# Vision tower: pixel-attention tokens, recurrent step, routed top-two experts

A Trainium2 kernel in raw Bass, and a series of changes to it. Each change is traced through the code, then its result is given.

The first block walks 64 units of 128 tokens through slots 0 to 66 on five engine programs. In slot k the engines work on unit k (`front`), k - 1 (`mid`), k - 2 (`back`), k - 3 (`end`) and on routing token tile k - 4 (`late`). SP streams pixels into three `xc` and four `xp` slots and stores the double-buffered `h2` and `tok` to `base_dram` and `rows_dram`, while the GpSimd queue scatters routed rows into per-group expert buffers. The second block runs 86 expert tiles through `turn_x`, `gelus` and `y_in`, then gathers two expert rows per token and adds them to the stored base. Explicit semaphores order the engines: steps raise counts, and readers and buffer reuses wait for counts computed from unit numbers.

## The inputs

The reference program's inputs, by name, type and shape:

~~~text
x: float32 [32, 256, 64, 64]
cls_tok: float32 [1, 1, 256]
L0_tok_ln_q_w: float32 [256]
L0_tok_ln_q_b: float32 [256]
L0_tok_Wq: float32 [256, 256]
L0_tok_ln_kv_w: float32 [256]
L0_tok_ln_kv_b: float32 [256]
L0_tok_Wkv: float32 [512, 256]
L0_tok_proj_w: float32 [256, 256]
L0_tok_proj_b: float32 [256]
L0_attn_W_ih: float32 [256, 256]
L0_attn_W_hh: float32 [256, 256]
L0_attn_b_ih: float32 [256]
L0_attn_b_hh: float32 [256]
L0_ffn_router_w: float32 [8, 256]
L0_ffn_w1: float32 [8, 256, 256]
L0_ffn_b1: float32 [8, 256]
L0_ffn_w2: float32 [8, 256, 256]
L0_ffn_b2: float32 [8, 256]
~~~

## The kernel

This version passes the check below. Parts that the changes do not touch are left out, as marked.

~~~python
from contextlib import ExitStack
import concourse.bass as bass
from concourse import mybir
P = 128
F32 = mybir.dt.float32
F16 = mybir.dt.float16
ALU = mybir.AluOpType
ACT = mybir.ActivationFunctionType
X = mybir.AxisListType.X
B, C, IMG, STRIDE = 32, 256, 64, 4
HEADS, E = 8, 8
NPIX = STRIDE * STRIDE
D = C // HEADS
CC = C // P
TOKS = (IMG // STRIDE) ** 2
UNITS = B * TOKS // P
HALVES = TOKS // P
GP = P // NPIX
G = P // GP
PIX = P * NPIX
XBUF = 4
TS = 4
SUB = TS * NPIX
SUBS = PIX // SUB
XPARTS = 4
WSC = 64.0
EPS = 1e-5
XC = 3
T_ALL = UNITS + 1
SIZES = [31, 23, 11]
GROUPS = range(len(SIZES))
FIRST = [sum(SIZES[:g]) for g in GROUPS]
WIDE = 2 * P
TILES = [(2 * P * n + E * (WIDE - 1)) // WIDE for n in SIZES]
TILES_ALL = sum(TILES)
NT, NMAX = max(TILES), max(SIZES)
RX = 2
XT, AHEAD = 8, 7
ROUND = 12582912.0
class Turn:
    width = 1
    def __init__(self, j, k):
        self.j, self.k = j, k
        self.two = k % 2
    def count(self, per, plus):
        return self.j * (self.width * per) + (self.k * per + plus)
class Unit(Turn):
    width = XBUF
    def __init__(self, j, k):
        super().__init__(j, k)
        self.x = k % XBUF
        self.c = k % XC
    def before(self, n=1):
        return Unit(self.j, self.k - n)
def wait(eng, sem, unit, per, plus):
    v = unit.count(per, plus)
    if isinstance(v, int) and v <= 0:
        return
    eng.wait_ge(sem, v)
def wait_all(eng, waits):
    values = [(sem, unit.count(per, plus)) for sem, unit, per, plus in waits]
    for _, v in values:
        eng.compute_val(v)
    for sem, v in values:
        if not isinstance(v, int) or v > 0:
            eng.wait_ge(sem, v)
def over_slots(eng, slot):
    for k in range(UNITS + 3):
        slot(eng, Unit(0, k), k < UNITS, 0 < k <= UNITS, 1 < k <= UNITS + 1, 2 < k <= UNITS + 2, k > 3)
def group_of(t):
    return [g for g in GROUPS if FIRST[g] <= t][-1]
def pieces_now(k):
    return [(g, k - FIRST[g] - SIZES[g] - 4) for g in GROUPS[:-1] if 0 <= k - FIRST[g] - SIZES[g] - 4 < 8]
def weights_now(k):
    return {UNITS - 1: [0], UNITS: [1], UNITS + 1: [2, 3]}.get(k, [])
def scatter_now(k):
    first = FIRST[0] + SIZES[0] + 4 + 8
    return [t for t in (2 * (k - first), 2 * (k - first) + 1) if 0 <= t < SIZES[0]]
def vit_tower(nc, xc_in, xp_in, cls_tok, ln_q_w, ln_q_b, wqT, ln_kv_w, ln_kv_w_col, ln_kv_b, wk, wvT, projT, proj_b,
              wihT, whhT, b_ih, b_hh, routerT, w1, b1, w2, b2, ident_in, spread_in, fold_in, pick_in, own_in, iota_in, tri_in, tile_in, before_in, out):
    base_dram = nc.dram_tensor("base_dram", [T_ALL, P, C], F32, kind="Internal").ap()
    rows_dram = nc.dram_tensor("rows_dram", [T_ALL, P, C], F32, kind="Internal").ap()
    xs_dram = [nc.dram_tensor(f"xs{g}_dram", [TILES[g] * WIDE, C], F32, kind="Internal").ap() for g in GROUPS]
    ys_dram = [nc.dram_tensor(f"ys{g}_dram", [TILES[g] * WIDE, C], F32, kind="Internal").ap() for g in GROUPS]
    ctx = ExitStack()
    with ctx:
        def sb(name, shape, dt=F32):
            return ctx.enter_context(nc.sbuf_tensor(name, shape, dt))
        def sem(name):
            return ctx.enter_context(nc.semaphore(name))
        ident = sb("ident", [P, P])
        cls_row = sb("cls_row", [B, C])
        bih_c = sb("bih_c", [P, CC])
        bhh_c = sb("bhh_c", [P, CC])
        rnn_b = sb("rnn_b", [P, CC])
        held = sb("held", [P, 1])
        half_neg = sb("half_neg", [P, G])
        b1_s = sb("b1_s", [P, E, CC])
        clsH = sb("clsH", [P, CC, B])
        xp_kept = [sb(f"xp{i}", [P, G, C]) for i in range(2)]
        xc_kept = sb("xc0", [P, CC, PIX])
        xt = [xc_kept[:, :, :].rearrange("p c (h i n) -> p c h i n", i=2, n=C)[:, i // 4, i % 4, :, :] for i in range(XT)]
        rw_s = sb("rw_s", [P, CC, E])
        tokT = sb("tokT", [P, CC, P])
        tok = [sb(f"tok{i}", [P, C]) for i in range(2)]
        ers = sb("ers", [P, 1])
# ... lines 107 to 131 left out
        def sa(name, shape, dt=F32):
            return stage_a.enter_context(nc.sbuf_tensor(name, shape, dt))
# ... lines 134 to 149 left out
        cvec = sa("cvec", [P, C])
        xc = [xc_kept] + [sa(f"xc{i}", [P, CC, PIX]) for i in range(1, XC)]
        xp = xp_kept + [sa(f"xp{i}", [P, G, C]) for i in range(2, XBUF)]
        rT = sa("rT", [P, C])
        rc = [sa(f"rc{i}", [P, C]) for i in range(XBUF)]
        qst = sa("qst", [P, 6])
        qmv = sa("qmv", [P, 2])
# ... lines 157 to 162 left out
        st = sa("st", [P, G // 2, 6])
        px_ve = sa("px_ve", [P, G])
        rs_px = sa("rs_px", [P, G])
        rs_wide = sa("rs_wide", [P, G, HEADS])
        rs_own = [sa(f"rs_own{i}", [P, G, TS]) for i in range(2)]
        rs_rep = sa("rs_rep", [P, P])
        sm = sa("sm", [P, SUBS // 4, SUB])
        sc = sa("sc", [P, GP, NPIX])
        mx = sa("mx", [P, GP])
        ex = sa("ex", [P, GP, NPIX])
        den = sa("den", [P, GP])
        rden = sa("rden", [P, GP])
        pr = sa("pr", [P, GP, NPIX])
        pd = sa("pd", [P, G, HEADS, TS])
        z_s = sa("z_s", [P, 2, 4, C])
        zT = sa("zT", [P, CC, HEADS, P])
        aT = sa("aT", [P, CC, P])
        h_s = [sa(f"h_s{i}", [P, C]) for i in range(2)]
        hst = sa("hst", [P, 6])
        hmv = sa("hmv", [P, 2])
        h_ve = sa("h_ve", [P, 1])
        h_rs = sa("h_rs", [P, 1])
        xn = sa("xn", [P, C])
        xnT = sa("xnT", [P, CC, P + 1])
        hT = [sa(f"hT{i}", [P, CC, P + 1]) for i in range(2)]
        zero = sa("zero", [P, C])
        xrow = [sa(f"xrow{i}", [P, C]) for i in range(RX)]
        pbank = [ctx.enter_context(nc.psum_tensor(f"bank{i}", [P, 512], F32)) for i in range(8)]
        FB, SB, AB, RB, BIG = pbank[0], pbank[1], pbank[2], pbank[3], pbank[4:8]
        names = """consts_in mem_set prep_pe prep_act prep_dve cls_pe cls_dve cls_pool w_ready
            rT_ps rT_done q_stat q_var q_ve_done q_rs_done rn_done rc_done rn_ps rnT_done q_ps qT_done u_ps u_done
            st_done px_ve_done px_done wide_done own_done rep_ps rep_done s_ps s_masked c_ps sc_done c_max c_sub ex_done
            p_sum p_rec p_done pt_ps pd_done z_ps z_done zt_ps zT_done a_ps aT_done pj_ps h_done h_stat h_var h_ve_done h_rs_done
            xn_done nt_ps xnT_done h_ps hT_done ht_ps h2_done clsH_done
            zero_set cls_turned e_stat e_var e_ve e_rs tok_done base_done et_ps tokT_done lg_ps lg_done
            tri_done ones_set route le_done oh_done rk_ps rk_done slots_done tab etab_done w_hi w_lo""".split()
        s = {n: sem(n) for n in names}
        xc_sem = [sem(f"xc{i}_in") for i in range(XC)]
        base_out = [sem(f"base{i}_out") for i in range(2)]
        row_out = [sem(f"row{i}_out") for i in range(2)]
        clear = [sem(f"rows{g}_clear") for g in GROUPS]
        xrow_in = [sem(f"xrow{i}_in") for i in range(RX)]
        sent = [sem(f"xrow{i}_sent") for i in range(RX)]
        w1_in, w2_in = sem("w1_in"), sem("w2_in")
        xp_sem = [sem(f"xp{i}_in") for i in range(XBUF)]
        stage = xc[2][:, :, :].rearrange("p c (h n) -> p (c h) n", n=C)
        raw_q, raw_v, sv, wk32, raw_wk = [stage[:, n * CC:(n + 1) * CC, :] for n in range(5)]
        vb_rep = stage[:, 11, :].rearrange("p (c n) -> p c n", n=P)
        vb_col, wk_sum, wk_mean = stage[:, 12, 0:CC], stage[:, 12, 8:8 + CC], stage[:, 12, 16:16 + CC]
        cst, cmv, cve, crs = [stage[0:B, 13, a:b] for a, b in ((0, 6), (8, 10), (12, 13), (16, 17))]
        cxn = stage[0:B, 14, :]
        lkv_w_row = stage[:, 15, :]
        tri32 = stage[:, 10, 0:P]
        stage_b = xc[1][:, :, :].rearrange("p c (h n) -> p (c h) n", n=C)
        projb_row = stage_b[:, 0, :]
        avg = stage_b[:, 1, 0:P]
        w1_in_s = xc[1][:, :, :].rearrange("p c n -> p (c n)").rearrange("p (e c n) -> p e c n", e=E, c=CC)
        w2_in_s = xc[2][:, :, :].rearrange("p c n -> p (c n)").rearrange("p (e c n) -> p e c n", e=E, c=CC)
        NCONST = 25
        tokens = ExitStack()
        block = tokens.enter_context(nc.Block())
        def unit_number(eng, u, ahead=0):
            n = u.j * XBUF + (u.k + ahead)
            return n if isinstance(n, int) else eng.snap(n, min_val=0, max_val=UNITS - 1)
        def wait_xc(eng, u):
            eng.wait_ge(xc_sem[u.c], XPARTS * 16 * (u.k // XC + 1))
        def wait_xp(eng, u):
            eng.wait_ge(xp_sem[u.x], XPARTS * (u.j * 16 + (u.k // XBUF + 1) * 16))
        given = []
        def in_turn(sp, landed, count):
            if given:
                sp.wait_ge(*given[-1])
            given.append((landed, 16 * XPARTS * count))
        def load_xc(sp, i, n):
            in_turn(sp, xc_sem[i], n // XC + 1)
            for q in range(XPARTS):
                c, h = q // 2, q % 2 * (PIX // 2)
                sp.dma_start(xc[i][:, c, h:h + PIX // 2], xc_in[n, :, c, h:h + PIX // 2]).then_inc(xc_sem[i], 16)
        def load_xp(sp, i, n):
            in_turn(sp, xp_sem[i], n // XBUF + 1)
            for q in range(XPARTS):
                g = slice(q * G // XPARTS, (q + 1) * G // XPARTS)
                sp.dma_start(xp[i][:, g, :], xp_in[n, :, g, :]).then_inc(xp_sem[i], 16)
        def route_stats(dve, t):
            dve.wait_ge(s["h2_done"], t + 1)
            dve.bn_stats(est[:, :], h2[t % 2][:, :]).then_inc(s["e_stat"], 1)
            dve.wait_ge(s["e_stat"], t + 1)
            dve.memset(held[:, :], 0.0)
            dve.bn_aggr(emv[:, :], est[:, :]).then_inc(s["e_var"], 1)
            dve.wait_ge(s["e_var"], t + 1)
            dve.tensor_scalar(eve[:, :], emv[:, 1:2], EPS, None, ALU.add).then_inc(s["e_ve"], 1)
        def route_norm(dve, t):
            dve.wait_ge(s["e_rs"], t + 1)
            if t >= 2:
                dve.wait_ge(s["base_done"], t - 1)
                dve.wait_ge(row_out[t % 2], 16 * (t // 2))
                dve.wait_ge(s["et_ps"], t - 1)
            dve.tensor_scalar(tok[t % 2][:, :], h2[t % 2][:, :], emv[:, 0:1], ers[:, 0:1], ALU.subtract,
                              ALU.mult).then_inc(s["tok_done"], 1)
        def cls_out(dve, bank):
            dve.wait_ge(s["cls_turned"], 1)
            dve.wait_ge(base_out[0], 16 * UNITS // 2)
            dve.tensor_tensor(h2[0][0:B, :], bank[0:B, 0:C], cls_row[:, :], ALU.add).then_inc(s["h2_done"], 1)
        def route_scale(pool, t):
            pool.wait_ge(s["e_ve"], t + 1)
            pool.tensor_tensor(ers[:, :], eve[:, :], half_neg[:, 0:1], ALU.pow).then_inc(s["e_rs"], 1)
        def route_base(pool, t):
            pool.wait_ge(s["tok_done"], t + 1)
            pool.tensor_tensor(h2[t % 2][:, :], h2[t % 2][:, :], tok[t % 2][:, :], ALU.add).then_inc(s["base_done"], 1)
        def turn_tok(pe, t, bank):
            pe.wait_ge(s["tok_done"], t + 1)
            if t == UNITS - 1:
                pe.wait_ge(s["h2_done"], T_ALL)
            if t + 4 >= UNITS:
                pe.wait_ge(s["lg_done"], t)
            if t + 4 < UNITS:
                pe.wait_ge(s["qT_done"], 2 * (t + 5))
            for c in range(CC):
                last = pe.transpose(bank[:, c * P:(c + 1) * P], tok[t % 2][:, c * P:(c + 1) * P], ident[:, :])
            last.then_inc(s["et_ps"], 1)
        def logits(pe, t, bank):
            pe.wait_ge(s["tokT_done"], t + 1)
            for c in range(CC):
                last = pe.matmul(bank[:, 256:256 + E], tokT[:, c, :], rw_s[:, c, :], start=(c == 0), stop=(c == CC - 1))
            last.then_inc(s["lg_ps"], 1)
        def turn_cls(pe, bank):
            pe.wait_ge(s["clsH_done"], B)
            pe.wait_ge(s["h2_done"], UNITS)
            for c in range(CC):
                last = pe.transpose(bank[0:B, c * P:(c + 1) * P], clsH[:, c, :], ident[:, :])
            last.then_inc(s["cls_turned"], 1)
        def route_turned(act, t, bank):
            act.wait_ge(s["et_ps"], t + 1)
            act.wait_ge(s["lg_ps"], t)
            act.activation(tokT[:, :, :].rearrange("p c t -> p (c t)"), bank[:, 0:C], ACT.Copy).then_inc(s["tokT_done"], 1)
        def route_logits(act, t, bank):
            act.wait_ge(s["lg_ps"], t + 1)
            act.activation(lg_all[:, t, :], bank[:, 256:256 + E], ACT.Copy).then_inc(s["lg_done"], 1)
        def keep_base(sp, t):
            sp.wait_ge(s["base_done"], t + 1)
            sp.dma_start(base_dram[t], h2[t % 2][:, :]).then_inc(base_out[t % 2], 16)
        def keep_row(sp, t):
            sp.wait_ge(s["tok_done"], t + 1)
            sp.dma_start(rows_dram[t], tok[t % 2][:, :]).then_inc(row_out[t % 2], 16)
        x_in = xp_sem + xc_sem + [sem(f"x{i}_in") for i in range(XT - XBUF - XC)]
        x_before = [XPARTS * 16 * len(range(i, UNITS, XBUF)) for i in range(XBUF)]
        x_before += [XPARTS * 16 * len(range(i, UNITS, XC)) for i in range(XC)] + [0] * (XT - XBUF - XC)
        def load_tile(sp, g, j, k):
            src = xs_dram[g][j * WIDE:(j + 1) * WIDE, :].rearrange("(p i) c -> p i c", i=2)
            sp.dma_start(xt[k % XT], src).then_inc(x_in[k % XT], 16)
        def row_ready(eng, t):
            for p in range(2):
                eng.wait_ge(row_out[p], 16 * len(range(p, FIRST[group_of(t)] + SIZES[group_of(t)], 2)))
        def load_row(sp, t, xrow=xrow, xrow_in=xrow_in, sent=sent, first=0):
            i, n = (t - first) % len(xrow), (t - first) // len(xrow)
            if n > 0:
                sp.wait_ge(sent[i], 32 * n)
            row_ready(sp, t)
            sp.dma_start(xrow[i][:, :], rows_dram[t]).then_inc(xrow_in[i], 16)
        def scatter(pool, t, xrow=xrow, xrow_in=xrow_in, sent=sent, first=0):
            g = group_of(t)
            i, q = (t - first) % len(xrow), (t - first) // len(xrow)
            n = B if t == UNITS else P
            pool.wait_ge(s["slots_done"], g + 1)
            pool.wait_ge(clear[g], 16 * ((2 * TILES[g] + 2) // 3))
            pool.wait_ge(xrow_in[i], 16 * (q + 1))
            for k in range(2):
                pool.indirect_dma_start(xs_dram[g], bass.IndirectOffsetOnAxis(ap=slot_u[k][0:n, t:t + 1], axis=0),
                                        xrow[i][0:n, :], None).then_inc(sent[i], 16)
        def chain_views(g):
            n = SIZES[g]
            S = {k: chain_s[:, i, 0:n * E].rearrange("p (t e) -> p t e", e=E)
                 for i, k in enumerate("ls le pb eq cand oh1 oh2".split())}
            S["p2"], S["rk"] = S["ls"], S["le"]
            T = {k: v[:, 0:n] for k, v in tiny.items()}
            return n, S, T
        def route_exp(act, g):
            n, S, T = chain_views(g)
            act.wait_ge(s["route"], ROUTE * g + 2)
            act.activation(S["le"], S["ls"], ACT.Exp).then_inc(s["le_done"], 1)
        def route_ranks(pe, g, bank):
            n = SIZES[g]
# ... lines 345 to 371 left out
            def where(i, oh):
                step(dve.tensor_reduce(T[i], S["cand"], X, ALU.min))
                step(dve.tensor_tensor(S[oh], io, over(T[i]), ALU.is_equal))
# ... lines 375 to 420 left out
        PARTS = [0, 2, 8, 14, 19, 21, 27, 33, 33]
        ROUTE = PARTS[-1]
        def experts_of(dve, g):
            n = TILES[g]
            ge = chain_s[:, 0:3, :].rearrange("p a n -> p (a n)")[:, 0:n * E].rearrange("p (t e) -> p t e", e=E)
            dve.tensor_tensor(cnt["upto"][:, :], cnt["off"][:, :], cnt["kf"][:, :], ALU.add).then_inc(s["tab"], 1)
            dve.wait_ge(s["tab"], 4 * g + 1)
            dve.tensor_tensor(ge, tile_no[:, 0:n].unsqueeze(2).to_broadcast([P, n, E]),
                              cnt["upto"][:, :].unsqueeze(1).to_broadcast([P, n, E]), ALU.is_ge).then_inc(s["tab"], 1)
            dve.wait_ge(s["tab"], 4 * g + 2)
            dve.tensor_reduce(ef[:, 0:n], ge, X, ALU.add).then_inc(s["tab"], 1)
            dve.wait_ge(s["tab"], 4 * g + 3)
            dve.tensor_scalar(ec[:, 0:n], ef[:, 0:n], E - 1.0, None, ALU.min).then_inc(s["tab"], 1)
            dve.wait_ge(s["tab"], 4 * g + 4)
            dve.tensor_copy(etab[g][:, :], ec[:, 0:n]).then_inc(s["etab_done"], 1)
        @block.sync
        def _(sp):
            row_of = lambda a, n: a.partition_broadcast(n)
            loads = [(ident[:, :], ident_in), (spread[:, :], spread_in), (fold[:, :], fold_in),
                     (pick[:, :], pick_in), (own[:, :], own_in),
                     (lq_w[:, :], ln_q_w), (lq_b[:, :], ln_q_b),
                     (lkv_w[:, :], ln_kv_w_col), (lkv_b[:, :], ln_kv_b),
                     (bih_c[:, :], b_ih), (bhh_c[:, :], b_hh),
                     (projb_row, row_of(proj_b, P)), (lkv_w_row, row_of(ln_kv_w, P)),
                     (cls_row[:, :], row_of(cls_tok, B)),
                     (raw_q, wqT.rearrange("(c p) n -> p c n", p=P)),
                     (raw_v, wvT.rearrange("(c p) n -> p c n", p=P)),
                     (raw_wk, wk.rearrange("(m p) n -> p m n", p=P)),
                     (pj_s[:, :, :], projT.rearrange("(c p) n -> p c n", p=P)),
                     (ih_s[:, :, :], wihT.rearrange("(c p) n -> p c n", p=P)),
                     (hh_s[:, :, :], whhT.rearrange("(c p) n -> p c n", p=P)),
                     (rw_s[:, :, :], routerT.rearrange("(c p) e -> p c e", p=P)),
                     (iota8[:, :], iota_in), (tri32, tri_in), (tile_no[:, :], tile_in[:, 0:NT]),
                     (before8[:, :, :], before_in.rearrange("p (a b) -> p a b", b=E))]
            assert len(loads) == NCONST
            for dst, src in loads:
                sp.dma_start(dst, src).then_inc(s["consts_in"], 16)
            sp.dma_start(b1_s[:, :, :], b1.rearrange("p (e c) -> p e c", e=E)).then_inc(s["consts_in"], 16)
            load_xp(sp, 0, 0)
            load_xc(sp, 0, 0)
            load_xp(sp, 1, 1)
            sp.wait_ge(s["w_ready"], 2)
            load_xc(sp, 1, 1)
            load_xp(sp, 2, 2)
            load_xc(sp, 2, 2)
            load_xp(sp, 3, 3)
            pieces = [(g, q, min(q + 3, 2 * TILES[g])) for g in GROUPS for q in range(0, 2 * TILES[g], 3)]
            sp.wait_ge(s["zero_set"], 1)
            def clear_rows(sp, n):
                g, q, e = pieces[n]
                sp.dma_start(xs_dram[g][q * P:e * P, :].rearrange("(k p) r -> p k r", p=P),
                             zero[:, :].unsqueeze(1).to_broadcast([P, e - q, C])).then_inc(clear[g], 16)
            def slot(sp, u, front, mid, back, end, late):
                v, t = u.before(), u.k - 4
                if mid and 0 <= u.k - 2 < len(pieces):
                    clear_rows(sp, u.k - 2)
                for q in scatter_now(u.k):
                    load_row(sp, q)
                if mid and v.k + XC < UNITS:
                    wait(sp, s["s_ps"], v, 1, 1)
                    load_xc(sp, v.c, v.k + XC)
                if u.k == UNITS - 1:
                    sp.wait_ge(s["s_ps"], UNITS - 2)
                    for e in range(E):
                        sp.dma_start(w1_in_s[:, e, :, :], w1[e].rearrange("(c p) n -> p c n", p=P)).then_inc(w1_in, 16)
                if u.k == UNITS:
                    sp.wait_ge(s["s_ps"], UNITS - 1)
                    for e in range(E):
                        sp.dma_start(w2_in_s[:, e, :, :], w2[e].rearrange("(c p) n -> p c n", p=P)).then_inc(w2_in, 16)
                if late:
                    keep_base(sp, t)
                    keep_row(sp, t)
                if mid and v.k + XBUF < UNITS:
                    wait(sp, s["z_ps"], v, 2, 2)
                    load_xp(sp, v.x, v.k + XBUF)
                if u.k == UNITS + 2:
                    sp.wait_ge(s["s_ps"], UNITS)
                    for q in range(RX):
                        sp.wait_ge(sent[q], 32 * len(range(q, SIZES[0], RX)))
                    for k in range(AHEAD):
                        load_tile(sp, 0, k, k)
            over_slots(sp, slot)
        @block.gpsimd
        def _(pool):
            pool.memset(zero[:, :], 0.0).then_inc(s["zero_set"], 1)
            pool.memset(ones16[:, :], 1.0).then_inc(s["ones_set"], 1)
            pool.memset(avg, 1.0 / C).then_inc(s["mem_set"], 1)
            pool.memset(half_neg[:, :], -0.5).then_inc(s["mem_set"], 1)
            for i in range(2):
                pool.memset(hT[i][:, :, :], 0.0).then_inc(s["mem_set"], 1)
            pool.memset(xnT[:, :, :], 0.0).then_inc(s["mem_set"], 1)
            pool.memset(ones[:, :], 1.0).then_inc(s["mem_set"], 1)
            pool.wait_ge(s["mem_set"], 6)
            pool.wait_ge(s["cls_dve"], 3)
            pool.tensor_tensor(crs, cve, half_neg[0:B, 0:1], ALU.pow).then_inc(s["cls_pool"], 1)
            def mean_scale(pool, u):
                wait(pool, s["q_ve_done"], u, 1, 1)
                pool.tensor_tensor(q_rs[:, :], q_ve[:, :], half_neg[:, 0:1], ALU.pow).then_inc(s["q_rs_done"], 1)
            def mean_base(pool, u):
                wait(pool, s["rT_done"], u, 1, 1)
                if isinstance(u.j, int) and u.j * XBUF + u.k == 0:
                    pool.wait_ge(s["w_ready"], 2)
                wait(pool, s["h_done"], u, 1, -3)
                pool.tensor_tensor(rc[u.x][:, :], rT[:, :], cvec[:, :], ALU.add).then_inc(s["rc_done"], 1)
            def pixel_scale(pool, u):
                wait(pool, s["px_ve_done"], u, 1, 1)
                wait(pool, s["own_done"], u, 1, 0)
                wait(pool, s["wide_done"], u, 1, 0)
                pool.tensor_tensor(rs_px[:, :], px_ve[:, :], half_neg[:, :], ALU.pow).then_inc(s["px_done"], 1)
                wait(pool, s["px_done"], u, 1, 1)
                wait(pool, s["rep_ps"], u, 1, 0)
                pool.tensor_tensor(rs_wide[:, :, :], rs_px[:, :].unsqueeze(2).to_broadcast([P, G, HEADS]),
                                   ones[:, :].unsqueeze(1).to_broadcast([P, G, HEADS]), ALU.mult).then_inc(s["wide_done"], 1)
                wait(pool, s["pd_done"], u, 1, -1)
                pool.tensor_tensor(rs_own[u.two][:, :, :], rs_px[:, :].unsqueeze(2).to_broadcast([P, G, TS]),
                                   own[:, :].unsqueeze(1).to_broadcast([P, G, TS]), ALU.mult).then_inc(s["own_done"], 1)
            def token_scale(pool, w):
                wait(pool, s["h_ve_done"], w, 1, 1)
                pool.tensor_tensor(h_rs[:, :], h_ve[:, :], half_neg[:, 0:1], ALU.pow).then_inc(s["h_rs_done"], 1)
            def keep_cls(pool, z):
                wait(pool, s["hT_done"], z, 2, 2)
                b = z.j * HALVES + z.k // HALVES
                pool.tensor_copy(clsH[:, :, bass.ds(b, 1)], hT[0][:, :, P:P + 1]).then_inc(s["clsH_done"], 1)
            def slot(pool, u, front, mid, back, end, late):
                w, z = u.before(2), u.before(3)
                if front:
                    mean_scale(pool, u)
                    mean_base(pool, u)
                if late:
                    route_scale(pool, u.k - 4)
                if front:
                    pixel_scale(pool, u)
                if back:
                    token_scale(pool, w)
                if end and z.two == 0:
                    keep_cls(pool, z)
                if late:
                    route_base(pool, u.k - 4)
                for t in scatter_now(u.k):
                    scatter(pool, t)
            over_slots(pool, slot)
        @block.scalar
        def _(act):
            act.wait_ge(s["consts_in"], 16 * (NCONST + 1))
            act.wait_ge(s["mem_set"], 6)
            for m in range(CC):
                act.activation(rnn_b[:, m:m + 1], bih_c[:, m:m + 1], ACT.Identity, bias=bhh_c[:, m:m + 1]).then_inc(s["prep_act"], 1)
            act.wait_ge(s["prep_pe"], 2)
            act.activation(vb_col, FB[:, 0:CC], ACT.Copy).then_inc(s["prep_act"], 1)
            act.activation(qb_col[:, :], FB[:, 8:8 + CC], ACT.Copy).then_inc(s["prep_act"], 1)
# ... lines 571 to 578 left out
            def rn_out(act, u):
                wait(act, s["rn_ps"], u, 1, 1)
                act.activation(rnT[:, :, :].rearrange("p c t -> p (c t)"), FB[:, 0:C], ACT.Copy).then_inc(s["rnT_done"], 1)
# ... lines 582 to 596 left out
            def exps(act, v):
                wait(act, s["c_sub"], v, 1, 1)
                act.activation(ex[:, :, :], sc[:, :, :], ACT.Exp).then_inc(s["ex_done"], 1)
# ... lines 600 to 627 left out
            def weights_high(act, k):
# ... lines 629 to 635 left out
                for e in range(k % 2 * 4, k % 2 * 4 + 4):
                    act.activation(dst[:, e, :, :], src[:, e, :, :], ACT.Copy, scale=WSC).then_inc(s["w_hi"], 1)
            def slot(act, u, front, mid, back, end, late):
                v, w, z = u.before(), u.before(2), u.before(3)
                if front:
# ... lines 641 to 658 left out
                if front:
                    u_out(act, u)
                if late:
                    route_turned(act, u.k - 4, FB)
                if end:
                    hidden(act, z)
                if late:
                    route_logits(act, u.k - 4, FB)
                if mid:
# ... lines 668 to 681 left out
        def _(pe):
# ... lines 683 to 825 left out
            def turn_h(pe, z):
# ... lines 827 to 829 left out
                last.then_inc(s["ht_ps"], 1)
            def slot(pe, u, front, mid, back, end, late):
                v, w, z = u.before(), u.before(2), u.before(3)
                if front:
# ... lines 834 to 857 left out
                if mid:
                    turn_p(pe, v)
                if late:
                    turn_tok(pe, u.k - 4, FB)
                if end:
# ... lines 863 to 866 left out
                if end:
                    turn_h(pe, z)
                if late:
                    logits(pe, u.k - 4, FB)
                for g, part in pieces_now(u.k):
# ... lines 872 to 881 left out
        def _(dve):
# ... lines 883 to 946 left out
            def total(dve, v):
                wait(dve, s["ex_done"], v, 1, 1)
                dve.tensor_reduce(den[:, :], ex[:, :, :], X, ALU.add).then_inc(s["p_sum"], 1)
# ... lines 950 to 985 left out
            def weights_low(dve, k):
                src, hi, lo = (w1_in_s, w1h, w1l) if k < 2 else (w2_in_s, w2h, w2l)
                for e in range(k % 2 * 4, k % 2 * 4 + 4):
                    dve.wait_ge(s["w_hi"], 4 * k + e % 4 + 1)
                    dve.scalar_tensor_tensor(lo[:, e, :, :], src[:, e, :, :], WSC, hi[:, e, :, :], ALU.mult,
                                             ALU.subtract).then_inc(s["w_lo"], 1)
            def slot(dve, u, front, mid, back, end, late):
                v, w, z = u.before(), u.before(2), u.before(3)
                if front:
# ... lines 995 to 997 left out
                    mean_norm(dve, u)
                if late:
                    route_stats(dve, u.k - 4)
                if mid:
                    unmask(dve, v)
                if end:
                    token_norm(dve, z)
                if late:
                    route_norm(dve, u.k - 4)
                if front:
# ... lines 1008 to 1031 left out
        N = TILES_ALL
        BEFORE = [sum(TILES[:g]) for g in GROUPS]
# ... lines 1034 to 1059 left out
        def tile_of(k):
            g = [g for g in GROUPS if BEFORE[g] <= k][-1]
            return g, k - BEFORE[g]
        def rows_of(t):
            return B if t == UNITS else P
        ready, final_step = [0.0], {}
        for t in range(T_ALL):
            ready.append(max(ready[-1] + 0.82, BEFORE[group_of(t)] + TILES[group_of(t)] + 3.5))
            if ready[-1] < N:
                final_step[t] = int(ready[-1]) + 1
        def finals_at(k, lag):
            return [t for t, step in final_step.items() if step + lag == k]
        LATE = range(len(final_step), T_ALL)
        rest = range(SIZES[0], T_ALL)
        def piece_at(k):
            return k // 2 - 4 if k % 2 == 0 and 0 <= k // 2 - 4 < 8 else None
# ... lines 1076 to 1078 left out
        def _(sp):
            def load_x(sp, k):
                g, j = tile_of(k)
                if j == 0 and g > 0:
                    for q in range(RX2):
                        sp.wait_ge(sent2[q], 32 * len(range(q, FIRST[g] + SIZES[g] - SIZES[0], RX2)))
                if k >= XT:
                    sp.wait_ge(s["tt_ps"], k - XT + 1)
                load_tile(sp, g, j, k)
            def store_y(sp, k):
                g, j = tile_of(k)
                sp.wait_ge(s["y_done"], k + 1)
                dst = ys_dram[g][j * WIDE:(j + 1) * WIDE, :].rearrange("(p i) c -> p i c", i=2)
                sp.dma_start(dst, y_s[k % YS][:, :, :]).then_inc(y_out[k % YS], 16)
            def load_base(sp, t):
                if t >= RF:
                    sp.wait_ge(s["f_mid"], t - RF + 1)
                sp.wait_ge(base_out[t % 2], 16 * (t // 2 + 1))
                sp.dma_start(hb[t % RF][:, :], base_dram[t]).then_inc(hb_in[t % RF], 16)
            def store_out(sp, t):
                sp.wait_ge(s["f_done"], t + 1)
                dst = out[:, 0, :] if t == UNITS else out[t // HALVES, 1 + t % HALVES * P:1 + (t % HALVES + 1) * P, :]
                sp.dma_start(dst, fin[t % RF][0:rows_of(t), :]).then_inc(out_done[t % RF], 16)
            sp.dma_start(b2_rep[:, :, :], b2.partition_broadcast(P)).then_inc(b2_in, 16)
            for k in range(N + 1):
                if k + AHEAD < N:
                    load_x(sp, k + AHEAD)
                if 0 <= k - 1 < N:
                    store_y(sp, k - 1)
                if k in (3, 5):
                    keep_row(sp, UNITS - 1 + (k - 3) // 2)
                    keep_base(sp, UNITS - 1 + (k - 3) // 2)
                for t in finals_at(k, -4):
                    load_base(sp, t)
                for t in finals_at(k, 3):
                    store_out(sp, t)
            for t in sorted(t for t, step in final_step.items() if step + 3 > N):
                store_out(sp, t)
            for t in LATE:
                load_base(sp, t)
                if t - 5 in LATE:
                    store_out(sp, t - 5)
            for t in LATE[-5:]:
                store_out(sp, t)
            for q in range(RF):
                sp.wait_ge(out_done[q], out_before[q] + 16 * len(range(q, T_ALL, RF)))
        @block2.gpsimd
        def _(pool):
            def gather(pool, t):
                g = group_of(t)
                n, q = rows_of(t), t % RF
                if t == FIRST[g]:
                    for i in range(YS):
                        pool.wait_ge(y_out[i], 16 * len(range(i, BEFORE[g] + TILES[g], YS)))
                if t >= RF:
                    pool.wait_ge(s["f_done"], t - RF + 1)
                for k, y in enumerate((y1, y2)):
                    pool.indirect_dma_start(y[q][0:n, :], None, ys_dram[g],
                                            bass.IndirectOffsetOnAxis(ap=slot_u[k][0:n, t:t + 1], axis=0)).then_inc(ga_in[q], 16)
            for t in (UNITS - 1, UNITS):
                route_scale(pool, t)
                route_base(pool, t)
            ring = (xrow2, xrow2_in, sent2, SIZES[0])
            for t in rest[:RX2 - 1]:
                load_row(pool, t, *ring)
            for t in rest:
                scatter(pool, t, *ring)
                if t + RX2 - 1 in rest:
                    load_row(pool, t + RX2 - 1, *ring)
            for t in range(T_ALL):
                gather(pool, t)
        @block2.scalar
        def _(act):
            def turned(act, k):
                act.wait_ge(s["tt_ps"], k + 1)
                if k >= 3:
                    act.wait_ge(s["l1_ps"], k - 2)
                act.activation(xT[k % 3][:, 0, :, :], TT[k % 2][:, :].rearrange("p (c n) -> p c n", c=CC),
                               ACT.Copy).then_inc(s["xT_done"], 1)
            def gelus(act, k):
                g, j = tile_of(k)
                if j == 0:
                    act.wait_ge(s["etab_done"], g + 1)
                e = act.value_load(etab[g][0:1, j:j + 1], min_val=0, max_val=E - 1)
                act.wait_ge(s["l1_ps"], k + 1)
                if k >= 2:
                    act.wait_ge(s["gl_done"], k - 1)
                if k >= 3:
                    act.wait_ge(s["y_ps"], k - 2)
                for m in range(CC):
                    for dst in (g32[k % 2], gh[k % 3]):
                        act.activation(dst[:, m, :], L1[k % 3][:, m * WIDE:(m + 1) * WIDE], ACT.Gelu,
                                       bias=b1_s[:, bass.ds(e, 1), m:m + 1].rearrange("p e n -> p (e n)"),
                                       scale=1.0 / WSC).then_inc(s["g_done"], 1)
            for k in range(-4, N):
                if k + 4 < N:
                    turned(act, k + 4)
                if 0 <= k + 2 < N:
                    gelus(act, k + 2)
                if k in (2, 4):
                    route_turned(act, UNITS - 2 + k // 2, RK)
                if k in (3, 5):
                    route_logits(act, UNITS - 2 + k // 2, RK)
                if piece_at(k) == 0:
                    route_exp(act, len(SIZES) - 1)
                if piece_at(k) == 4:
                    ranks_out(act, len(SIZES) - 1, RK)
        @block2.tensor
        def _(pe):
            mm = pe.matmul
            def turn_x(pe, k):
                pe.wait_ge(x_in[k % XT], x_before[k % XT] + 16 * (k // XT + 1))
                if k >= 2:
                    pe.wait_ge(s["xl_done"], k - 1)
                for q in range(CC):
                    for i in range(2):
                        last = pe.transpose(TT[k % 2][:, (2 * q + i) * P:(2 * q + i + 1) * P],
                                            xt[k % XT][:, i, q * P:(q + 1) * P], ident[:, :])
                last.then_inc(s["tt_ps"], 1)
            def expert(pe, k):
# ... lines 1199 to 1250 left out
        def _(dve):
            def halves(dve, k):
                dve.wait_ge(s["g_done"], 4 * k + 4)
                if k >= 2:
                    dve.wait_ge(s["y_ps"], k - 1)
                dve.tensor_tensor(gl[k % 2][:, :, :], g32[k % 2][:, :, :], gh[k % 3][:, :, :],
                                  ALU.subtract).then_inc(s["gl_done"], 1)
            def low(dve, k):
                dve.wait_ge(s["xT_done"], k + 1)
                dve.tensor_tensor(xT[k % 3][:, 1, :, :], TT[k % 2][:, :].rearrange("p (c n) -> p c n", c=CC),
                                  xT[k % 3][:, 0, :, :], ALU.subtract).then_inc(s["xl_done"], 1)
            def y_in(dve, k):
                g, j = tile_of(k)
                if k == 0:
                    dve.wait_ge(b2_in, 16)
                e = dve.value_load(etab[g][0:1, j:j + 1], min_val=0, max_val=E - 1)
                dve.wait_ge(s["y_ps"], k + 1)
                if k >= YS:
                    dve.wait_ge(y_out[k % YS], 16 * (k // YS))
                dve.scalar_tensor_tensor(y_s[k % YS][:, :, :], Y[k % 2][:, :].rearrange("p (i c) -> p i c", i=2), 1.0 / WSC,
                                         b2_rep[:, bass.ds(e, 1), :].to_broadcast([P, 2, C]),
                                         ALU.mult, ALU.add).then_inc(s["y_done"], 1)
            def final(dve, t):
                n, q = rows_of(t), t % RF
                dve.wait_ge(ga_in[q], ga_before[q] + 32 * (t // RF + 1))
                dve.wait_ge(hb_in[q], 16 * (t // RF + 1))
                dve.scalar_tensor_tensor(mid[t % 2][0:n, :], y1[q][0:n, :], gate[0][0:n, t:t + 1], hb[q][0:n, :], ALU.mult,
                                         ALU.add).then_inc(s["f_mid"], 1)
                dve.wait_ge(s["f_mid"], t + 1)
                if t >= RF:
                    dve.wait_ge(out_done[q], out_before[q] + 16 * (t // RF))
                dve.scalar_tensor_tensor(fin[q][0:n, :], y2[q][0:n, :], gate[1][0:n, t:t + 1], mid[t % 2][0:n, :], ALU.mult,
                                         ALU.add).then_inc(s["f_done"], 1)
            for k in range(-4, N + 1):
                if 0 <= k - 1 < N:
                    y_in(dve, k - 1)
                if 0 <= k + 1 < N:
                    halves(dve, k + 1)
                if 0 <= k + 4 < N:
                    low(dve, k + 4)
                if k in (0, 2):
                    route_stats(dve, UNITS - 1 + k // 2)
                if k in (1, 3):
                    route_norm(dve, UNITS - 1 + k // 2)
                if k == 1:
                    cls_out(dve, RK)
                if piece_at(k) is not None:
                    route_piece(dve, len(SIZES) - 1, piece_at(k))
                for t in finals_at(k, 0):
                    final(dve, t)
            for t in LATE:
                final(dve, t)
        experts.close()
def kernel(x, cls_tok, L0_tok_ln_q_w, L0_tok_ln_q_b, L0_tok_Wq, L0_tok_ln_kv_w, L0_tok_ln_kv_b, L0_tok_Wkv,
# ... lines 1305 to 1315 left out
    def col(a):
        return np.asarray(a).reshape(C // P, P).T
    arrays = {
# ... lines 1319 to 1332 left out
        "iota_in": np.tile(np.arange(E, dtype=np.float32) - E, (P, 1)),
        "tri_in": (pix[:, None] < pix[None, :]).astype(np.float32),
        "tile_in": np.tile(np.arange(P, dtype=np.float32), (P, 1)),
        "before_in": np.tile((np.arange(E)[None, :] < np.arange(E)[:, None]).astype(np.float32).reshape(-1), (P, 1)),
# ... lines 1337 to 1339 left out
    args = [nc.dram_tensor(k, v.shape, mb.dt.from_np(v.dtype), kind="ExternalInput").ap() for k, v in arrays.items()]
    out = nc.dram_tensor("tower_out", (B, TOKS + 1, C), mb.dt.from_np(np.dtype("float32")), kind="ExternalOutput").ap()
# ... lines 1342 to 1345 left out
~~~

## The check

Each version is built for the chip and then run in the instruction-level simulator with its race detector on. The run must end, and the outputs must be finite and agree with the reference within bounds. A version can fail by a data race (a PSUM bank conflict among them), a semaphore race, a deadlock, NaN or inf, wrong values, a read of memory that it has not written, or a refusal by the build. The simulator fills memory that was never written with NaN and refuses most reads of bytes that still belong to an earlier tile.

## Change 1, to the kernel above

This one passes the check and is taken as given; some later changes start from it.

~~~diff
--- before.py
+++ after.py
@@ -228,18 +228,11 @@
             eng.wait_ge(xc_sem[u.c], XPARTS * 16 * (u.k // XC + 1))
         def wait_xp(eng, u):
             eng.wait_ge(xp_sem[u.x], XPARTS * (u.j * 16 + (u.k // XBUF + 1) * 16))
-        given = []
-        def in_turn(sp, landed, count):
-            if given:
-                sp.wait_ge(*given[-1])
-            given.append((landed, 16 * XPARTS * count))
         def load_xc(sp, i, n):
-            in_turn(sp, xc_sem[i], n // XC + 1)
             for q in range(XPARTS):
                 c, h = q // 2, q % 2 * (PIX // 2)
                 sp.dma_start(xc[i][:, c, h:h + PIX // 2], xc_in[n, :, c, h:h + PIX // 2]).then_inc(xc_sem[i], 16)
         def load_xp(sp, i, n):
-            in_turn(sp, xp_sem[i], n // XBUF + 1)
             for q in range(XPARTS):
                 g = slice(q * G // XPARTS, (q + 1) * G // XPARTS)
                 sp.dma_start(xp[i][:, g, :], xp_in[n, :, g, :]).then_inc(xp_sem[i], 16)
@@ -273,7 +266,7 @@
             pe.wait_ge(s["tok_done"], t + 1)
             if t == UNITS - 1:
                 pe.wait_ge(s["h2_done"], T_ALL)
-            if t + 4 >= UNITS:
+            if t >= UNITS - 1:
                 pe.wait_ge(s["lg_done"], t)
             if t + 4 < UNITS:
                 pe.wait_ge(s["qT_done"], 2 * (t + 5))
~~~

## Change 2, to the kernel above

~~~diff
--- before.py
+++ after.py
@@ -239,7 +239,6 @@
                 c, h = q // 2, q % 2 * (PIX // 2)
                 sp.dma_start(xc[i][:, c, h:h + PIX // 2], xc_in[n, :, c, h:h + PIX // 2]).then_inc(xc_sem[i], 16)
         def load_xp(sp, i, n):
-            in_turn(sp, xp_sem[i], n // XBUF + 1)
             for q in range(XPARTS):
                 g = slice(q * G // XPARTS, (q + 1) * G // XPARTS)
                 sp.dma_start(xp[i][:, g, :], xp_in[n, :, g, :]).then_inc(xp_sem[i], 16)
~~~

The change removes the `in_turn` call from `load_xp`, so only the `load_xc` loads wait for one another. Two things are to be checked: whether every `load_xp` into a slot of `xp` is issued after the slot's last reader, and whether each `xp_sem` count reached in `wait_xp` and `turn_x` can come only from the loads it stands for.

Unit n + 4 takes the `xp` slot of unit n. In `sync` slot k, with v = k - 1, the kept line `wait(sp, s["z_ps"], v, 2, 2)` stands ahead of `load_xp(sp, v.x, v.k + XBUF)`. `in_turn` waited only on `xc_sem` and `xp_sem` counts, which SP's own earlier loads raise, and such a landing tells nothing about a reader on another engine. The line that holds load n + 4 behind the readers of unit n is therefore the `z_ps` wait, and it still does.

A load is 4 DMAs, 64 increments. `wait_xp` for unit 9 asks `xp_sem[1]` for 192, the sum of loads 1, 5 and 9. Load 13 goes out only at `z_ps` 20, when unit 9's readers have passed that wait, so only the full sum issued meets the count. Other slots raise other semaphores.

In `turn_x` tile 0 asks for 1024 + 16, again everything issued, and tile 8 is loaded only after `tt_ps` reaches 1. The `load_xc` calls still wait in turn, each on a load already issued.

Verdict: it passes the check.

Result: the version passed the check.

## Change 3, on top of change 1

~~~diff
--- before.py
+++ after.py
@@ -35,7 +35,7 @@
 TILES_ALL = sum(TILES)
 NT, NMAX = max(TILES), max(SIZES)
 RX = 2
-XT, AHEAD = 8, 7
+XT, AHEAD = 8, 5
 ROUND = 12582912.0
 class Turn:
     width = 1
@@ -480,9 +480,6 @@
                     sp.wait_ge(s["s_ps"], UNITS - 1)
                     for e in range(E):
                         sp.dma_start(w2_in_s[:, e, :, :], w2[e].rearrange("(c p) n -> p c n", p=P)).then_inc(w2_in, 16)
-                if late:
-                    keep_base(sp, t)
-                    keep_row(sp, t)
                 if mid and v.k + XBUF < UNITS:
                     wait(sp, s["z_ps"], v, 2, 2)
                     load_xp(sp, v.x, v.k + XBUF)
@@ -492,6 +489,9 @@
                         sp.wait_ge(sent[q], 32 * len(range(q, SIZES[0], RX)))
                     for k in range(AHEAD):
                         load_tile(sp, 0, k, k)
+                if late:
+                    keep_base(sp, t)
+                    keep_row(sp, t)
             over_slots(sp, slot)
         @block.gpsimd
         def _(pool):
~~~

The change lowers `AHEAD` from 7 to 5 and moves `keep_base` and `keep_row` behind the `load_xp` and `load_tile` steps of the `sync` slot. Two things are to be checked: whether the waits now ahead of `keep_base` and `keep_row` can be met without their stores, and whether every tile is loaded once and in time for `turn_x`.

In `sync` slot k the stores are those of t = k - 4. `tok[t % 2]` is next written by `route_norm` for t + 2, in slot k + 2. `h2[t % 2]` is next filled for unit t + 2, which is z in slot k + 1. Newly ahead of the stores stand, up to slot 60, `z_ps` at 2k for v = k - 1 and, in slot 66, `s_ps` at 64 and `sent` at 512 and 480. Unit v is the `mid` unit of slot k, as in `unmask(dve, v)` and `turn_p(pe, v)`, ahead of slot k + 1. The scatters behind `sent` run in slots 43 to 58 on rows 0 to 30, stored by slot 34. No wait needs a store behind it.

Slot 66 loads tiles 0 to 4; `load_x(sp, k + AHEAD)` for k = 0 to 80 loads 5 to 85, so all 86 come once. In round k SP issues tile k + 5, then waits for `y_done` k. Turning tile k + 6 needs `xl_done` k + 5 from `low(dve, k + 4)`, which DVE runs after `y_in(dve, k - 1)`. So `y_done` k needs no tile beyond k + 5.

Verdict: it passes the check.

Result: the version passed the check.

## Change 4, on top of change 1

~~~diff
--- before.py
+++ after.py
@@ -480,9 +480,6 @@
                     sp.wait_ge(s["s_ps"], UNITS - 1)
                     for e in range(E):
                         sp.dma_start(w2_in_s[:, e, :, :], w2[e].rearrange("(c p) n -> p c n", p=P)).then_inc(w2_in, 16)
-                if late:
-                    keep_base(sp, t)
-                    keep_row(sp, t)
                 if mid and v.k + XBUF < UNITS:
                     wait(sp, s["z_ps"], v, 2, 2)
                     load_xp(sp, v.x, v.k + XBUF)
~~~

The change removes the `keep_base` and `keep_row` calls from the `sync` slot, leaving those in the second block. Two things are to be checked: whether `base_out` and `row_out` reach the counts that `route_norm`, `cls_out`, `row_ready` and `load_base` wait for, and whether every row of `base_dram` and `rows_dram` is written before `load_base` or `load_row` reads it.

`base_out` and `row_out` are raised only by `keep_base` and `keep_row`. The calls left are in the second block, at k = 3 and 5, for t = 63 and 64. `h2` and `tok` have two buffers each. `route_norm` reuses `tok[t % 2]` at `row_out[t % 2]` 16 * (t // 2), and `cls_out` reuses `h2[0]` for token 64 at `base_out[0]` 512, the same formula. Unit 2 thus needs `base_out[0]` at 16 to enter `h2[0]`, in slot 5, ahead of its `route_norm` in slot 6. The count is 0, and DVE stops.

The circle closes on SP. In slot 6 it waits for `z_ps` 12, unit 5. That unit's scores pass through `unmask(dve, v)` in DVE's slot 6, behind the stopped step. `z_ps` never reaches 12, so SP never leaves slot 6 and never reaches the remaining stores.

Rows 0 to 62 of `base_dram` and `rows_dram` also have no writer left, but `load_row` starts in slot 43 and `load_base` in the second block, both beyond the point where everything stands.

Verdict: it deadlocks.

Result: the version deadlocked.

~~~text
DeadlockException: Deadlock detected!
simulate(): machine quiescent with 41 timeline(s) still parked — deadlock:
  core 0 I-1031: parked on SemWait { wait: SyncWait { sync_type: semaphore, id: 113, ant_name: Some("q_ve_done"), wait_mode: sem_ge_imm, wait_value: Some(7), wait_reg: None }, receive_overhead_ns: 35 }
  core 0 I-1033: parked on DeviceAcquire { device: Engine { engine: Pool, component: WAIT_STAGE }, role: OTHER, parts: DeviceParts { mask: 65535, mode: 0 } }
  core 0 I-169: parked on SemWait { wait: SyncWait { sync_type: semaphore, id: 142, ant_name: Some("z_ps"), wait_mode: sem_ge_imm, wait_value: Some(12), wait_reg: None }, receive_overhead_ns: 0 }
[cut]
~~~
